# A change to a kernel

A Trainium2 kernel in Tile. Each change is traced through the code before it is run; then its result is given, and at the end why.

## The kernel

This version passes the check below. Parts that the changes do not touch are left out, as marked.

~~~python
import math
from contextlib import ExitStack
import concourse.bass as bass
import concourse.tile as tile
from concourse import mybir
from concourse.masks import make_identity
from concourse._compat import with_exitstack
F32 = mybir.dt.float32
BF16 = mybir.dt.bfloat16
I32 = mybir.dt.int32
AF = mybir.ActivationFunctionType
ALU = mybir.AluOpType
AX = mybir.AxisListType
PSUM = bass.MemoryType.PSUM
P = 128
D = 256
EPS = 1e-5
JH = 13
JC = 9
JS = 6
WC = 384
DI = 512
NG = DI // P
DS = 16
DTR = 16
DA = 64
TOP_P = 0.9
NEG = -1e30
LN15 = math.log(1.5)
SEG = 104
RP0, RPT = 6, 7
TIES = 16
UNDER = 24.0
KC = 416
@with_exitstack
def gnn_kernel(ctx: ExitStack, tc: tile.TileContext, n: int, a: dict, out: bass.AP):
    nc = tc.nc
    nt = -(-n // P)
    npad = nt * P
    consts = ctx.enter_context(tc.tile_pool(name="consts", bufs=1))
    keep = ctx.enter_context(tc.tile_pool(name="keep", bufs=1))
    small = ctx.enter_context(tc.tile_pool(name="small", bufs=4))
    ident = consts.tile([P, P], F32, name="ident")
    make_identity(nc, ident)
    eps_t = consts.tile([P, 1], F32, name="eps_t")
    nc.vector.memset(eps_t, EPS)
    rdeg = consts.tile([P, nt], F32, name="rdeg")
    X = keep.tile([P, nt, D], F32, name="X")
    def load(pool, name):
        t = pool.tile(list(a[name].shape), F32, name=name)
        nc.sync.dma_start(t, a[name])
        return t
    def load_row(pool, name):
        src = a[name]
        t = pool.tile([P, D], F32, name=name)
        nc.sync.dma_start(t, bass.AP(tensor=src.tensor, offset=src.offset, ap=[[0, P], [1, D]]))
        return t
    def rstd_of(dst, var):
        std = small.tile([P, var.shape[1]], F32, name="std")
        nc.scalar.activation(std, var, AF.Sqrt, bias=eps_t)
        nc.vector.reciprocal(dst, std)
    def stats(mv, y):
        st = small.tile([P, 6], F32, name="bnst")
        nc.vector.bn_stats(st, y)
        nc.vector.bn_aggr(mv, st)
    def standardize(dst, y, mean, rstd):
        nc.vector.tensor_scalar(dst, y, mean, rstd, op0=ALU.subtract, op1=ALU.mult)
    def layernorm(dst, y):
        mv = small.tile([P, 2], F32, name="mv")
        stats(mv, y)
        rs = small.tile([P, 1], F32, name="rs")
        rstd_of(rs, mv[:, 1:2])
        standardize(dst, y, mv[:, 0:1], rs)
    def transposed(pool, psum, src, name):
        pt = psum.tile([P, D // P, P], F32, name="ps")
        for k in range(D // P):
            nc.tensor.transpose(pt[:, k, :], src[:, k * P:(k + 1) * P], ident)
        t = pool.tile([P, D // P, P], F32, name=name)
        nc.scalar.copy(t, pt)
        return t
    def aggregate(atp, psum, it, rhs, cols, jh=JH):
        acc = psum.tile([P, cols], F32, name="acc")
        for j0 in range(0, nt, jh):
            m = min(jh, nt - j0)
            at = atp.tile([P, jh, P], F32, name="at")
            nc.sync.dma_start(at[:, :m, :], a["adjT"][it][:, j0:j0 + m, :])
            for j in range(m):
                nc.tensor.matmul(acc, at[:, j, :], rhs[:, j0 + j, :],
                                 start=(j0 + j == 0), stop=(j0 + j == nt - 1))
        return acc
    def attend(pool, psum, w, rhs):
        acc = psum.tile([P, D], F32, name="acc")
        for j0 in range(0, nt, 4):
            m = min(4, nt - j0)
            pt = psum.tile([P, 4, P], F32, name="ps")
            for j in range(m):
                nc.tensor.transpose(pt[:, j, :], w[:, (j0 + j) * P:(j0 + j + 1) * P], ident)
            wt = pool.tile([P, 4, P], F32, name="wt", bufs=3)
            nc.scalar.copy(wt[:, :m, :], pt[:, :m, :])
            for j in range(m):
                nc.tensor.matmul(acc, wt[:, j, :], rhs[:, j0 + j, :],
                                 start=(j0 + j == 0), stop=(j0 + j == nt - 1))
        return acc
    with tc.tile_pool(name="l01", bufs=1) as xpool:
        X0 = xpool.tile([P, nt, D], F32, name="X0")
        with tc.tile_pool(name="l0", bufs=1) as pool, tc.tile_pool(name="l0w", bufs=2) as work, \
                tc.tile_pool(name="l0at", bufs=4) as atp, \
                tc.tile_pool(name="l0p", bufs=2, space=PSUM) as psum:
            xa = pool.tile([P, nt, D + 1], F32, name="xa")
# ... lines 110 to 112 left out
            for it in range(nt):
                xt = work.tile([P, D // P, P], F32, name="xt")
                nc.sync.dma_start(xt, a["xT"][:, :, it * P:(it + 1) * P])
                acc = aggregate(atp, psum, it, xa, D + 1)
                deg = small.tile([P, 1], F32, name="deg")
                nc.vector.tensor_scalar_add(deg, acc[:, D:D + 1], 1.0)
                nc.vector.reciprocal(rdeg[:, it:it + 1], deg)
                m = work.tile([P, D], F32, name="m")
                nc.vector.tensor_scalar_mul(m, acc[:, :D], rdeg[:, it:it + 1])
                mt = transposed(work, psum, m, "mt")
                po = psum.tile([P, D], F32, name="po")
                for k in range(4):
                    nc.tensor.matmul(po, xt[:, k, :] if k < 2 else mt[:, k - 2, :], w0[:, k, :],
                                     start=(k == 0), stop=(k == 3))
                y = work.tile([P, D], F32, name="y")
                nc.vector.tensor_add(y, po, xa[:, it, :D])
                layernorm(X0[:, it, :], y)
        with tc.tile_pool(name="l1b", bufs=1) as wpool, tc.tile_pool(name="l1aw", bufs=2) as cwork, \
                tc.tile_pool(name="l1at", bufs=3) as atp, tc.tile_pool(name="l1c", bufs=2) as ch, \
                tc.tile_pool(name="l1t", bufs=4) as tmp, tc.tile_pool(name="l1s", bufs=3) as work, \
                tc.tile_pool(name="l1p", bufs=2, space=PSUM) as psum, \
                tc.tile_pool(name="l1q", bufs=1, space=PSUM) as cpsum, \
                tc.tile_pool(name="l1y", bufs=1, space=PSUM) as ypsum:
            gw = load(wpool, "gcn_w")
            gb = wpool.tile([1, D], F32, name="gcn_b")
            nc.sync.dma_start(gb, bass.AP(tensor=a["gcn_b"].tensor, offset=a["gcn_b"].offset, ap=[[0, 1], [1, D]]))
            one = wpool.tile([1, P], F32, name="one")
            nc.vector.memset(one, 1.0)
            def by_channel(name):
                t = wpool.tile([P, D // P], F32, name=name)
                nc.sync.dma_start(t, bass.AP(tensor=a[name].tensor, offset=a[name].offset, ap=[[1, P], [P, D // P]]))
                return t
            g1, b1 = by_channel("ln1_g"), by_channel("ln1_b")
            w_in, conv_w, conv_b, w_xp, w_dt, b_dt, d_skip, w_out, A = (
                load(wpool, x) for x in
                ("w_in", "conv_w", "conv_b", "w_xp", "w_dt", "b_dt", "D_skip", "w_out", "A_log"))
            nc.scalar.activation(A, A, AF.Exp)
            nc.vector.tensor_scalar_mul(A, A, -1.0)
            carry = wpool.tile([P, DS, NG], F32, name="carry")
            nc.vector.memset(carry, 0.0)
            last = wpool.tile([P, NG, 3], F32, name="last")
            nc.vector.memset(last, 0.0)
            R = DTR + 2 * DS
            nch = -(-npad // WC)
            hTs = {}
            def scratch(name):
                return tmp.tile([P, NG, 3 + WC], F32, name="t")
            def convolve():
                for it in range(nt):
                    c, i = divmod(it * P, WC)
                    if i == 0:
                        hTs[c] = ch.tile([P, D // P, WC], F32, name="hT")
                    acc = cpsum.tile([P, D], F32, name="acc")
                    for j in range(nt):
                        if j % JC == 0:
                            m = min(JC, nt - j)
                            at = atp.tile([P, JC, P], F32, name="at")
                            nc.sync.dma_start(at[:, :m, :], a["adjT"][it][:, j:j + m, :])
                        nc.tensor.matmul(acc, at[:, j % JC, :], X0[:, j, :], start=(j == 0), stop=(j == nt - 1))
                        if j % JS == JS - 1:
                            yield it
                    m = cwork.tile([P, D], F32, name="m")
                    nc.scalar.copy(m, acc)
                    mt = transposed(cwork, cpsum, m, "mt")
                    po = cpsum.tile([P, D], F32, name="acc")
                    for k in range(2):
                        nc.tensor.matmul(po, mt[:, k, :], gw[:, k, :], start=(k == 0), stop=False)
                    nc.tensor.matmul(po, one, gb, start=False, stop=True)
                    h = cwork.tile([P, D], F32, name="h")
                    nc.scalar.activation(h, po, AF.Relu)
                    mv = small.tile([P, 2], F32, name="mv")
                    stats(mv, h)
                    rs = small.tile([P, 1], F32, name="rs")
                    rstd_of(rs, mv[:, 1:2])
                    standardize(h, h, mv[:, 0:1], rs)
                    pt = cpsum.tile([P, D // P, P], F32, name="ps")
                    for k in range(2):
                        nc.tensor.transpose(pt[:, k, :], h[:, k * P:(k + 1) * P], ident)
                        nc.scalar.activation(hTs[c][:, k, i:i + P], pt[:, k, :], AF.Identity,
                                             scale=g1[:, k:k + 1], bias=b1[:, k:k + 1])
                    yield it + 1
            stream = convolve()
            done = 0
            def pump(steps=1, tiles=0):
                nonlocal done
                while steps > 0 or done < min(tiles, nt):
                    t = next(stream, None)
                    if t is None:
                        return
                    done, steps = t, steps - 1
            def project(c, g, w):
                ps = psum.tile([P, WC], F32, name="ps")
                for k in range(2):
                    nc.tensor.matmul(ps[:, :w], w_in[:, k, g * P:(g + 1) * P], hTs[c][:, k, :w],
                                     start=(k == 0), stop=(k == 1))
                return ps[:, :w]
            def head(c):
                w = min(WC, npad - c * WC)
                xc = scratch("xc")
                nc.vector.tensor_copy(xc[:, :, :3], last)
                u = ch.tile([P, NG, WC], F32, name="u")[:, :, :w]
                for g in range(NG):
                    nc.scalar.copy(xc[:, g, 3:3 + w], project(c, g, w))
                    ug = u[:, g, :]
                    nc.vector.tensor_scalar(ug, xc[:, g, 0:w], conv_w[:, g, 0:1], conv_b[:, g:g + 1],
                                            op0=ALU.mult, op1=ALU.add)
                    for k in range(1, 4):
                        nc.vector.scalar_tensor_tensor(ug, xc[:, g, k:k + w], conv_w[:, g, k:k + 1], ug,
                                                       op0=ALU.mult, op1=ALU.add)
                nc.vector.tensor_copy(last, xc[:, :, w:w + 3])
                nc.scalar.activation(u, u, AF.Silu)
                ps = psum.tile([P, WC], F32, name="ps")
                for g in range(NG):
                    nc.tensor.matmul(ps[:R, :w], w_xp[:, g, :], u[:, g, :],
                                     start=(g == 0), stop=(g == NG - 1))
                dbc = ch.tile([R, WC], F32, name="dbc")
                nc.scalar.copy(dbc[:, :w], ps[:R, :w])
                dt = ch.tile([P, NG, WC], F32, name="dt")[:, :, :w]
                e, e1 = scratch("e")[:, :, :w], scratch("e1")[:, :, :w]
                for g in range(NG):
                    ps = psum.tile([P, WC], F32, name="ps")
                    nc.tensor.matmul(ps[:, :w], w_dt[:, g * P:(g + 1) * P], dbc[:DTR, :w],
                                     start=True, stop=True)
                    nc.scalar.activation(dt[:, g, :], ps[:, :w], AF.Identity, bias=b_dt[:, g:g + 1])
                    nc.scalar.activation(e[:, g, :], ps[:, :w], AF.Abs, bias=b_dt[:, g:g + 1])
                nc.scalar.activation(e, e, AF.Exp, scale=-1.0)
                nc.vector.tensor_scalar_add(e1, e, 1.0)
                nc.vector.scalar_tensor_tensor(e, e1, 1.0, e, op0=ALU.subtract, op1=ALU.subtract)
                nc.scalar.activation(e1, e1, AF.Ln)
                nc.vector.tensor_sub(e1, e1, e)
                nc.vector.scalar_tensor_tensor(dt, dt, 0.0, e1, op0=ALU.max, op1=ALU.add)
                du = ch.tile([P, NG, WC], F32, name="du")[:, :, :w]
                nc.vector.tensor_mul(du, dt, u)
                return u, dbc, dt, du
            def scan(dbc, dt, du, s, ys):
                w = dt.shape[2]
                bc = []
                for r in (DTR + s, DTR + DS + s):
                    ps = psum.tile([P, WC], F32, name="ps")
                    nc.tensor.matmul(ps[:, :w], ident[:R, r:r + 1].to_broadcast([R, P]), dbc[:, :w],
                                     start=True, stop=True)
                    row = work.tile([P, 1, WC], F32, name="row", bufs=4)
                    nc.scalar.copy(row[:, 0, :w], ps[:, :w])
                    bc.append(row[:, :, :w].to_broadcast([P, NG, w]))
                dA = work.tile([P, NG, WC], F32, name="dA", bufs=2)[:, :, :w]
                for g in range(NG):
                    nc.scalar.activation(dA[:, g, :], dt[:, g, :], AF.Exp, scale=A[:, g, s:s + 1])
                h = work.tile([P, NG, WC], F32, name="h")[:, :, :w]
                nc.vector.tensor_mul(h, du, bc[0])
                for g in range(NG):
                    nc.vector.tensor_tensor_scan(h[:, g, :], dA[:, g, :], h[:, g, :], initial=carry[:, s, g:g + 1],
                                                 op0=ALU.mult, op1=ALU.add)
                nc.vector.tensor_copy(carry[:, s, :], h[:, :, w - 1])
                nc.vector.tensor_mul(h, h, bc[1])
                for g in range(NG):
                    nc.tensor.matmul(ys[g][:, :w], ident, h[:, g, :], start=(s == 0), stop=(s == DS - 1))
            def tail(c, u, ys):
                w = u.shape[2]
                sz, y = scratch("sz")[:, :, :w], scratch("y")[:, :, :w]
                for g in range(NG):
                    nc.scalar.activation(sz[:, g, :], project(c, NG + g, w), AF.Silu)
                for g in range(NG):
                    nc.vector.scalar_tensor_tensor(y[:, g, :], u[:, g, :], d_skip[:, g:g + 1], ys[g][:, :w],
                                                   op0=ALU.mult, op1=ALU.add)
                nc.vector.tensor_mul(y, y, sz)
                nt_c = w // P
                xo = cwork.tile([P, WC // P, D], F32, name="xo")
                mv = small.tile([P, WC // P, 2], F32, name="mvc")
                for i in range(nt_c):
                    po = psum.tile([P, WC], F32, name="ps")[:, :D]
                    for g in range(NG):
                        nc.tensor.matmul(po, y[:, g, i * P:(i + 1) * P], w_out[:, g, :],
                                         start=(g == 0), stop=(g == NG - 1))
                    nc.vector.tensor_add(xo[:, i, :], X0[:, c * WC // P + i, :], po)
                    stats(mv[:, i, :], xo[:, i, :])
                rs = small.tile([P, WC // P], F32, name="rsc")
                rstd_of(rs[:, :nt_c], mv[:, :nt_c, 1])
                for i in range(nt_c):
                    nc.gpsimd.tensor_scalar(X[:, c * WC // P + i, :], xo[:, i, :], mv[:, i, 0:1], rs[:, i:i + 1],
                                            op0=ALU.subtract, op1=ALU.mult)
            tw = WC // P
            pump(tiles=tw + 1)
            nxt = head(0)
            for c in range(nch):
                u, dbc, dt, du = nxt
                ys = [ypsum.tile([P, WC], F32, name=f"y{g}") for g in range(NG)]
                for s in range(DS):
                    scan(dbc, dt, du, s, ys)
                    pump()
                    if s == 9 and c + 1 < nch:
                        pump(tiles=(c + 2) * tw)
                        nxt = head(c + 1)
                tail(c, u, ys)
    with tc.tile_pool(name="l2", bufs=1) as pool, tc.tile_pool(name="l2w", bufs=2) as work, \
            tc.tile_pool(name="l2p", bufs=3, space=PSUM) as psum:
        wg = load(pool, "gat_w")
        asr, ads = (load_row(pool, x) for x in ("attn_src", "attn_dst"))
        H = pool.tile([P, nt, D], F32, name="H")
        col = pool.tile([P, nt, 2], F32, name="col")
        src = pool.tile([P, npad], F32, name="src")
        mv_all = pool.tile([P, nt, 2], F32, name="mv_all")
        rs_all = pool.tile([P, nt], F32, name="rs_all")
        for it in range(nt):
            xt = transposed(work, psum, X[:, it, :], "xt")
            po = psum.tile([P, D], F32, name="acc")
            for k in range(2):
                nc.tensor.matmul(po, xt[:, k, :], wg[:, k, :], start=(k == 0), stop=(k == 1))
            nc.scalar.copy(H[:, it, :], po)
            for k, v in enumerate((asr, ads)):
                scr = work.tile([P, D], F32, name="scr")
                nc.vector.scalar_tensor_tensor(scr, H[:, it, :], 1.0, v, op0=ALU.mult, op1=ALU.mult,
                                               accum_out=col[:, it, k:k + 1])
        for j0 in range(0, nt, 4):
            m = min(4, nt - j0)
            pt = psum.tile([P, 4, P], F32, name="ps")
            for j in range(m):
                nc.tensor.transpose(pt[:, j, :], col[:, j0 + j, 0:1].to_broadcast([P, P]), ident)
            nc.scalar.copy(src[:, j0 * P:(j0 + m) * P], pt[:, :m, :].rearrange("p a b -> p (a b)"))
        for it in range(nt):
            ad = work.tile([P, n], F32, name="ad")
            nc.sync.dma_start(ad, a["adj"][it * P:(it + 1) * P, :])
            s = work.tile([P, npad], F32, name="s", bufs=3)
            if npad > n:
                nc.vector.memset(s[:, n:], 0.0)
            sn = s[:, :n]
            nc.scalar.activation(sn, src[:, :n], AF.Identity, bias=col[:, it, 1:2])
            nc.vector.scalar_tensor_tensor(sn, sn, 0.2, sn, op0=ALU.mult, op1=ALU.max)
            nc.vector.scalar_tensor_tensor(sn, ad, 0.0, sn, op0=ALU.is_gt, op1=ALU.mult)
            neg = small.tile([P, 1], F32, name="neg")
            nc.vector.reduce_max(neg, sn, axis=AX.X)
            nc.vector.tensor_scalar_mul(neg, neg, -1.0)
            nc.scalar.activation(sn, sn, AF.Exp, bias=neg)
            den = small.tile([P, 1], F32, name="den")
            nc.vector.scalar_tensor_tensor(sn, ad, 0.0, sn, op0=ALU.is_gt, op1=ALU.mult, accum_out=den)
            nc.vector.tensor_scalar_add(den, den, 1e-8)
            nc.vector.reciprocal(den, den)
            acc = attend(work, psum, s, H)
            o = work.tile([P, D], F32, name="o")
            nc.vector.tensor_scalar_mul(o, acc, den)
            ex = work.tile([P, D], F32, name="ex")
            nc.vector.tensor_scalar_min(ex, o, 0.0)
            nc.scalar.activation(ex, ex, AF.Exp)
            nc.vector.scalar_tensor_tensor(o, o, 0.0, X[:, it, :], op0=ALU.max, op1=ALU.add)
            nc.vector.scalar_tensor_tensor(X[:, it, :], ex, -1.0, o, op0=ALU.add, op1=ALU.add)
            stats(mv_all[:, it, :], X[:, it, :])
        rstd_of(rs_all, mv_all[:, :, 1])
        for it in range(nt):
            standardize(X[:, it, :], X[:, it, :], mv_all[:, it, 0:1], rs_all[:, it:it + 1])
    with tc.tile_pool(name="l3", bufs=1) as pool, tc.tile_pool(name="l3s", bufs=4) as sm:
        w1, u1, u2 = (load(pool, x) for x in ("W1", "U1", "U2"))
        w2 = pool.tile([DA, 2 * DA], F32, name="w2")
        w3 = pool.tile([P, 2, 2 * DA], F32, name="w3")
# ... lines 365 to 369 left out
        pw = pool.tile([P, 23], F32, name="pw")
        for k in range(23):
            nc.vector.memset(pw[:, k:k + 1], 2.0 ** -(k + 1))
        ones = pool.tile([P, 8 * RPT], F32, name="ones")
        nc.vector.memset(ones, 1.0)
        count = pool.tile([P, TIES], F32, name="count")
        for k in range(TIES):
            nc.vector.memset(count[:, k:k + 1], k)
        valid = pool.tile([P, 1], F32, name="valid")
        if npad > n:
            nc.vector.reduce_sum(valid, ident[:, P - (npad - n):], axis=AX.X)
            nc.vector.tensor_scalar(valid, valid, -1.0, 1.0, op0=ALU.mult, op1=ALU.add)
        else:
            nc.vector.memset(valid, 1.0)
        Xa = pool.tile([P, nt, D], F32, name="Xa")
        Xf = pool.tile([P, nt, D], F32, name="Xf")
        nseg = npad // SEG
        def keys(work, psum, xs):
            kT = pool.tile([2 * DA, half], F32, name="kT")
            for it in range(nt):
                xt = transposed(work, psum, xs[:, it, :], "xt")
                pk = psum.tile([2 * DA, P], F32, name="ps")
                for k in range(2):
                    nc.tensor.matmul(pk, w3[:, k, :], xt[:, k, :], start=(k == 0), stop=(k == 1))
                a, j = (0, it) if it * P < half else (DA, it - half // P)
                nc.scalar.copy(kT[a:a + DA, j * P:(j + 1) * P], pk[a:a + DA, :])
            return kT
        def query(work, psum, xs, it):
            xt = transposed(work, psum, xs[:, it, :], "xt")
            p1 = psum.tile([DA, P], F32, name="ps")
            for k in range(2):
                nc.tensor.matmul(p1, w1[:, k, :], xt[:, k, :], start=(k == 0), stop=(k == 1))
            q1 = work.tile([DA, P], F32, name="q1")
            nc.scalar.copy(q1, p1)
            p2 = psum.tile([2 * DA, P], F32, name="ps")
            nc.tensor.matmul(p2, w2, q1, start=True, stop=True)
            q = work.tile([2 * DA, P], F32, name="q")
            nc.scalar.copy(q, p2)
            return q
        def logits(work, psum, xs, kT, it, bufs):
            q = query(work, psum, xs, it)
            e = work.tile([P, npad], F32, name="e", bufs=bufs)
            if npad > n:
                nc.gpsimd.memset(e[:, n:], NEG)
            for c0 in range(0, half, KC):
                for a in (0, DA):
                    c = c0 + (half if a else 0)
                    w = min(KC, n - c)
                    pl = psum.tile([P, 512], F32, name="ps")
                    nc.tensor.matmul(pl[:, :w], q[a:a + DA, :], kT[a:a + DA, c0:c0 + w], start=True, stop=True)
                    nc.scalar.copy(e[:, c:c + w], pl[:, :w])
            return e
        def segment_tops(work, z):
            cand = work.tile([P, nseg * 8], F32, name="cand")
            for s in range(nseg):
                nc.vector.max(cand[:, s * 8:(s + 1) * 8], z[:, s * SEG:(s + 1) * SEG])
            return cand
        def ranked(work, cand, rounds):
            top = work.tile([P, 8 * RPT], F32, name="top")
            for r in range(rounds):
                nc.vector.max(top[:, r * 8:(r + 1) * 8], cand)
                if r + 1 < rounds:
                    nc.vector.match_replace(cand, top[:, r * 8:(r + 1) * 8], cand, NEG)
            return top
        def exponentials(e, mx, total):
            neg = sm.tile([P, 1], F32, name="neg")
            nc.vector.tensor_scalar(neg, mx, -1.0, LN15, op0=ALU.mult, op1=ALU.add)
            nc.scalar.activation(e, e, AF.Exp, bias=neg, accum_out=total)
            return neg
        def crossing(work, v, top, k, base, lim):
            cs = work.tile([P, 8 * RPT], F32, name="cs")
            nc.vector.tensor_tensor_scan(cs[:, :k], ones[:, :k], top[:, :k], initial=base, op0=ALU.mult, op1=ALU.add)
            vs = work.tile([P, 8 * RPT], F32, name="vs")
            nc.vector.scalar_tensor_tensor(vs[:, :k], cs[:, :k], lim, top[:, :k], op0=ALU.is_ge, op1=ALU.mult)
            nc.vector.reduce_max(v, vs[:, :k], axis=AX.X)
            return cs
        def limit(total):
            lim = sm.tile([P, 1], F32, name="lim")
            nc.vector.tensor_scalar_mul(lim, total, TOP_P)
            return lim
        def search_short(work, e, total, v, kept):
            top = ranked(work, segment_tops(work, e), RP0)
            k = 8 * RP0
            neg = exponentials(e, top[:, 0:1], total)
            nc.scalar.activation(top[:, :k], top[:, :k], AF.Exp, bias=neg)
            crossing(work, v, top, k, 0.0, limit(total))
            nc.vector.scalar_tensor_tensor(e, e, v, e, op0=ALU.is_ge, op1=ALU.mult, accum_out=kept)
        def search_long(work, e, total, v, kept):
            m8 = sm.tile([P, 8], F32, name="m8")
            nc.vector.max(m8, e)
            hneg = sm.tile([P, 1], F32, name="hneg")
            nc.vector.tensor_scalar(hneg, m8[:, 0:1], -0.5, LN15 / 2, op0=ALU.mult, op1=ALU.add)
            junk = work.tile([P, npad], BF16, name="ajunk", bufs=1)
            root = sm.tile([P, 1], F32, name="root")
            nc.scalar.activation(junk, e, AF.Exp, bias=hneg, scale=0.5, accum_out=root)
            exponentials(e, m8[:, 0:1], total)
            lim = limit(total)
            def t1(name):
                return sm.tile([P, 1], F32, name=name)
# ... lines 469 to 472 left out
            z = work.tile([P, npad], F32, name="z", bufs=1)
            djunk = work.tile([P, npad], BF16, name="djunk", bufs=1)
            def over(c, m):
                nc.vector.scalar_tensor_tensor(djunk, e, c, e, op0=ALU.is_ge, op1=ALU.mult, accum_out=m)
            m1, m2, sg = t1("m1"), t1("m2"), t1("sg")
            nc.scalar.activation(junk, e, AF.Sign, bias=c1, scale=-1.0, accum_out=sg)
            over(c1, m1)
            rc = t1("rc")
            nc.vector.reciprocal(rc, c1)
            na, k1 = t1("na"), t1("k1")
            nc.vector.tensor_scalar(na, m1, lim, rc, op0=ALU.subtract, op1=ALU.mult)
            nc.vector.tensor_scalar(k1, sg, -0.5, npad / 2, op0=ALU.mult, op1=ALU.add)
            den, nu, p, q = t1("den"), t1("nu"), t1("p"), t1("q")
            nc.vector.tensor_scalar(den, k1, 0.5, UNDER, op0=ALU.mult, op1=ALU.add)
# ... lines 487 to 517 left out
            r, rep = t1("r"), sm.tile([P, TIES], F32, name="rep")
# ... lines 519 to 526 left out
        def normalizer(kept, total):
            rt = sm.tile([P, 1], F32, name="rt")
            nc.vector.reciprocal(rt, total)
            f = sm.tile([P, 1], F32, name="f")
            nc.vector.tensor_scalar(f, kept, rt, 1e-12, op0=ALU.mult, op1=ALU.max)
            nc.vector.reciprocal(f, f)
            nc.vector.tensor_mul(f, f, rt)
            return f
        def attention(work, psum, dst, xs, e, total, kept):
            f = normalizer(kept, total)
            acc = attend(work, psum, e, xs)
            nc.scalar.mul(dst, acc, f)
        def top_p(work, e, total):
            lim = limit(total)
            junk = work.tile([P, n], BF16, name="junk", bufs=1)
            c = sm.tile([P, 1], F32, name="c")
            nc.vector.memset(c, 2.0 ** -7)
            d = sm.tile([P, 1], F32, name="d")
            mass = sm.tile([P, 1], F32, name="mass")
            def over():
                nc.vector.scalar_tensor_tensor(junk, e, c, e, op0=ALU.is_ge, op1=ALU.mult, accum_out=mass)
# ... lines 548 to 552 left out
            bits = sm.tile([P, 23], F32, name="bits")
# ... lines 554 to 560 left out
            ties = sm.tile([P, 1], F32, name="ties")
# ... lines 562 to 565 left out
            r = work.tile([P, n], F32, name="rank", bufs=1)
# ... lines 567 to 569 left out
            kept = sm.tile([P, 1], F32, name="kept")
            nc.vector.scalar_tensor_tensor(e, e, 1.0, r, op0=ALU.mult, op1=ALU.mult, accum_out=kept)
            return kept
        def attention_any(work, psum, dst, xs, kT, it):
            e = logits(work, psum, xs, kT, it, 1)
            m8 = sm.tile([P, 8], F32, name="m8")
            nc.vector.max(m8, e)
            total = sm.tile([P, 1], F32, name="total")
            exponentials(e, m8[:, 0:1], total)
            kept = top_p(work, e[:, :n], total)
            f = normalizer(kept, total)
            acc = attend(work, psum, e, xs)
            nc.scalar.mul(dst, acc, f)
        def diffuse(work, atp, psum, dst, xs, it):
            acc = aggregate(atp, psum, it, xs, D, 9)
            t = work.tile([P, D], F32, name="t")
            nc.vector.tensor_add(t, acc, xs[:, it, :])
            nc.vector.tensor_scalar_mul(dst, t, rdeg[:, it:it + 1])
        def finish(work, psum, it, xf2, xa2):
            pz = psum.tile([P, D], F32, name="acc")
# ... lines 590 to 593 left out
            h = work.tile([P, D], F32, name="h")
# ... lines 595 to 602 left out
        def unresolved(psum, tot_all, v_all, kept_all):
            tol = 4e-6
            a = sm.tile([P, nt], F32, name="fa", bufs=1)
            f1 = sm.tile([P, nt], F32, name="f1", bufs=1)
            f2 = sm.tile([P, nt], F32, name="f2", bufs=1)
# ... lines 608 to 614 left out
            pf = psum.tile([1, nt], F32, name="ps")
            nc.tensor.matmul(pf, ones[:, 0:1], f1, start=True, stop=True)
            fl = pool.tile([1, nt + 1], I32, name="fl")
            nc.vector.tensor_copy(fl[:, :nt], pf)
            s = sm.tile([1, 1], F32, name="fs", bufs=1)
# ... lines 620 to 622 left out
        def sums(name):
            return pool.tile([P, nt], F32, name=name)
        def one_pass(xs, search, step):
            tot_all, v_all, kept_all = sums("tot_all"), sums("v_all"), sums("kept_all")
            with tc.tile_pool(name="l3w", bufs=2) as work, tc.tile_pool(name="l3at", bufs=3) as atp, \
                    tc.tile_pool(name="l3p", bufs=3, space=PSUM) as psum:
                kT = keys(work, psum, xs)
                def ahead(it):
                    e = logits(work, psum, xs, kT, it, 3)
                    search(work, e, tot_all[:, it:it + 1], v_all[:, it:it + 1], kept_all[:, it:it + 1])
                    return e
# ... lines 634 to 641 left out
            with tc.If(bad > 0):
                for it in range(nt):
                    b = nc.values_load(fl[0:1, it:it + 1])
                    with tc.If(b > 0):
                        with tc.tile_pool(name="l3w", bufs=2) as work, tc.tile_pool(name="l3at", bufs=2) as atp, \
                                tc.tile_pool(name="l3p", bufs=3, space=PSUM) as psum:
                            step(it, work, psum, atp, lambda dst: attention_any(work, psum, dst, xs, kT, it), again=True)
        def first(it, work, psum, atp, attend_to, again=False):
            attend_to(Xa[:, it, :])
            if not again:
                diffuse(work, atp, psum, Xf[:, it, :], X, it)
        def second(it, work, psum, atp, attend_to, again=False):
            xa2 = work.tile([P, D], F32, name="xa2")
            attend_to(xa2)
            xf2 = work.tile([P, D], F32, name="xf2")
            diffuse(work, atp, psum, xf2, Xf, it)
            finish(work, psum, it, xf2, xa2)
        one_pass(X, search_short, first)
        one_pass(Xa, search_long, second)
def kernel(**inputs):
# ... lines 662 to 666 left out
    nt = -(-n // P)
    npad = nt * P
    def rows(w):
        return w.reshape(w.shape[0] // P, P, *w.shape[1:]).swapaxes(0, 1)
    x = np.pad(i["x"], ((0, npad - n), (0, 0)))
# ... lines 672 to 705 left out
    aps = {
        k: nc.dram_tensor(f"in_{k}", v.shape, mybir.dt.from_np(v.dtype), kind="ExternalInput").ap()
        for k, v in arrays.items()
    }
    out = nc.dram_tensor("out", (n, D), F32, kind="ExternalOutput").ap()
# ... lines 711 to 715 left out
~~~

## The check

Each version is built for the chip and then run in the instruction-level simulator with its race detector on. The run must end, and the outputs must be finite and agree with the reference within bounds. A version can fail by a data race, a semaphore race, a deadlock, NaN or inf, wrong values, a read of memory that it has not written, or a refusal by the build. The simulator fills memory that was never written with NaN and refuses most reads of bytes that still belong to an earlier tile. Tile gives a tile its slot at its first write; tiles of one tag take their slots in the order in which the code first writes them, while other ready work may be reordered; a deadlock over slots is found when the kernel is built.

## Change 1, to the kernel above

~~~diff
--- before.py
+++ after.py
@@ -17,8 +17,7 @@
 EPS = 1e-5
 JH = 13
 JC = 9
-JS = 6
-WC = 384
+WC = 512
 DI = 512
 NG = DI // P
 DS = 16
@@ -127,10 +126,10 @@
                 y = work.tile([P, D], F32, name="y")
                 nc.vector.tensor_add(y, po, xa[:, it, :D])
                 layernorm(X0[:, it, :], y)
-        with tc.tile_pool(name="l1b", bufs=1) as wpool, tc.tile_pool(name="l1aw", bufs=2) as cwork, \
-                tc.tile_pool(name="l1at", bufs=3) as atp, tc.tile_pool(name="l1c", bufs=2) as ch, \
-                tc.tile_pool(name="l1t", bufs=4) as tmp, tc.tile_pool(name="l1s", bufs=3) as work, \
-                tc.tile_pool(name="l1p", bufs=2, space=PSUM) as psum, \
+        with tc.tile_pool(name="l1b", bufs=1) as wpool, tc.tile_pool(name="l1aw", bufs=1) as cwork, \
+                tc.tile_pool(name="l1at", bufs=2) as atp, tc.tile_pool(name="l1c", bufs=2) as ch, \
+                tc.tile_pool(name="l1t", bufs=3) as tmp, tc.tile_pool(name="l1s", bufs=2) as work, \
+                tc.tile_pool(name="l1p", bufs=3, space=PSUM) as psum, \
                 tc.tile_pool(name="l1q", bufs=1, space=PSUM) as cpsum, \
                 tc.tile_pool(name="l1y", bufs=1, space=PSUM) as ypsum:
             gw = load(wpool, "gcn_w")
@@ -154,43 +153,55 @@
             nc.vector.memset(last, 0.0)
             R = DTR + 2 * DS
             nch = -(-npad // WC)
-            hTs = {}
-            def scratch(name):
+            tw = WC // P
+            hTs, us, szs = {}, {}, {}
+            def scratch():
                 return tmp.tile([P, NG, 3 + WC], F32, name="t")
             def convolve():
+                rest = None
                 for it in range(nt):
-                    c, i = divmod(it * P, WC)
-                    if i == 0:
-                        hTs[c] = ch.tile([P, D // P, WC], F32, name="hT")
-                    acc = cpsum.tile([P, D], F32, name="acc")
+                    cb = cpsum.tile([P, 2, D], F32, name="cb")
+                    acc, tp = cb[:, 0, :], cb[:, 1, :]
                     for j in range(nt):
                         if j % JC == 0:
                             m = min(JC, nt - j)
                             at = atp.tile([P, JC, P], F32, name="at")
                             nc.sync.dma_start(at[:, :m, :], a["adjT"][it][:, j:j + m, :])
                         nc.tensor.matmul(acc, at[:, j % JC, :], X0[:, j, :], start=(j == 0), stop=(j == nt - 1))
-                        if j % JS == JS - 1:
+                        if j % JC == JC - 1:
+                            if rest is not None:
+                                rest()
+                                rest = None
                             yield it
                     m = cwork.tile([P, D], F32, name="m")
                     nc.scalar.copy(m, acc)
-                    mt = transposed(cwork, cpsum, m, "mt")
-                    po = cpsum.tile([P, D], F32, name="acc")
+                    yield it
                     for k in range(2):
-                        nc.tensor.matmul(po, mt[:, k, :], gw[:, k, :], start=(k == 0), stop=False)
-                    nc.tensor.matmul(po, one, gb, start=False, stop=True)
+                        nc.tensor.transpose(tp[:, k * P:(k + 1) * P], m[:, k * P:(k + 1) * P], ident)
+                    mt = cwork.tile([P, D], F32, name="mt")
+                    nc.scalar.copy(mt, tp)
+                    for k in range(2):
+                        nc.tensor.matmul(acc, mt[:, k * P:(k + 1) * P], gw[:, k, :], start=(k == 0), stop=False)
+                    nc.tensor.matmul(acc, one, gb, start=False, stop=True)
                     h = cwork.tile([P, D], F32, name="h")
-                    nc.scalar.activation(h, po, AF.Relu)
+                    nc.scalar.activation(h, acc, AF.Relu)
                     mv = small.tile([P, 2], F32, name="mv")
                     stats(mv, h)
                     rs = small.tile([P, 1], F32, name="rs")
                     rstd_of(rs, mv[:, 1:2])
                     standardize(h, h, mv[:, 0:1], rs)
-                    pt = cpsum.tile([P, D // P, P], F32, name="ps")
-                    for k in range(2):
-                        nc.tensor.transpose(pt[:, k, :], h[:, k * P:(k + 1) * P], ident)
-                        nc.scalar.activation(hTs[c][:, k, i:i + P], pt[:, k, :], AF.Identity,
-                                             scale=g1[:, k:k + 1], bias=b1[:, k:k + 1])
-                    yield it + 1
+                    def rest(it=it, h=h):
+                        c, i = divmod(it * P, WC)
+                        if i == 0:
+                            hTs[c] = ch.tile([P, D // P, WC], F32, name="hT")
+                        pt = psum.tile([P, WC], F32, name="ps")
+                        for k in range(2):
+                            nc.tensor.transpose(pt[:, k * P:(k + 1) * P], h[:, k * P:(k + 1) * P], ident)
+                            nc.scalar.activation(hTs[c][:, k, i:i + P], pt[:, k * P:(k + 1) * P], AF.Identity,
+                                                 scale=g1[:, k:k + 1], bias=b1[:, k:k + 1])
+                    yield it
+                rest()
+                yield nt
             stream = convolve()
             done = 0
             def pump(steps=1, tiles=0):
@@ -208,9 +219,9 @@
                 return ps[:, :w]
             def head(c):
                 w = min(WC, npad - c * WC)
-                xc = scratch("xc")
+                xc = scratch()
                 nc.vector.tensor_copy(xc[:, :, :3], last)
-                u = ch.tile([P, NG, WC], F32, name="u")[:, :, :w]
+                u = us[c] = ch.tile([P, NG, WC], F32, name="u")[:, :, :w]
                 for g in range(NG):
                     nc.scalar.copy(xc[:, g, 3:3 + w], project(c, g, w))
                     ug = u[:, g, :]
@@ -219,90 +230,129 @@
                     for k in range(1, 4):
                         nc.vector.scalar_tensor_tensor(ug, xc[:, g, k:k + w], conv_w[:, g, k:k + 1], ug,
                                                        op0=ALU.mult, op1=ALU.add)
+                    yield None
                 nc.vector.tensor_copy(last, xc[:, :, w:w + 3])
                 nc.scalar.activation(u, u, AF.Silu)
+                yield None
                 ps = psum.tile([P, WC], F32, name="ps")
                 for g in range(NG):
                     nc.tensor.matmul(ps[:R, :w], w_xp[:, g, :], u[:, g, :],
                                      start=(g == 0), stop=(g == NG - 1))
                 dbc = ch.tile([R, WC], F32, name="dbc")
                 nc.scalar.copy(dbc[:, :w], ps[:R, :w])
-                dt = ch.tile([P, NG, WC], F32, name="dt")[:, :, :w]
-                e, e1 = scratch("e")[:, :, :w], scratch("e1")[:, :, :w]
+                yield None
+                v, e, e1 = (scratch()[:, :, :w] for _ in range(3))
                 for g in range(NG):
                     ps = psum.tile([P, WC], F32, name="ps")
                     nc.tensor.matmul(ps[:, :w], w_dt[:, g * P:(g + 1) * P], dbc[:DTR, :w],
                                      start=True, stop=True)
-                    nc.scalar.activation(dt[:, g, :], ps[:, :w], AF.Identity, bias=b_dt[:, g:g + 1])
+                    nc.scalar.activation(v[:, g, :], ps[:, :w], AF.Identity, bias=b_dt[:, g:g + 1])
                     nc.scalar.activation(e[:, g, :], ps[:, :w], AF.Abs, bias=b_dt[:, g:g + 1])
+                yield None
                 nc.scalar.activation(e, e, AF.Exp, scale=-1.0)
                 nc.vector.tensor_scalar_add(e1, e, 1.0)
                 nc.vector.scalar_tensor_tensor(e, e1, 1.0, e, op0=ALU.subtract, op1=ALU.subtract)
                 nc.scalar.activation(e1, e1, AF.Ln)
+                yield None
                 nc.vector.tensor_sub(e1, e1, e)
-                nc.vector.scalar_tensor_tensor(dt, dt, 0.0, e1, op0=ALU.max, op1=ALU.add)
-                du = ch.tile([P, NG, WC], F32, name="du")[:, :, :w]
+                dt = ch.tile([P, NG, WC], F32, name="dt", bufs=1)[:, :, :w]
+                nc.vector.scalar_tensor_tensor(dt, v, 0.0, e1, op0=ALU.max, op1=ALU.add)
+                du = ch.tile([P, NG, WC], F32, name="du", bufs=1)[:, :, :w]
                 nc.vector.tensor_mul(du, dt, u)
-                return u, dbc, dt, du
-            def scan(dbc, dt, du, s, ys):
+                yield dbc, dt, du
+            def gate_input(c):
+                w = us[c].shape[2]
+                sz = szs[c] = ch.tile([P, NG, WC], F32, name="sz", bufs=1)[:, :, :w]
+                for g in range(NG):
+                    nc.scalar.activation(sz[:, g, :], project(c, NG + g, w), AF.Silu)
+            def rows(x, s):
+                dbc, dt, du = x
                 w = dt.shape[2]
                 bc = []
                 for r in (DTR + s, DTR + DS + s):
                     ps = psum.tile([P, WC], F32, name="ps")
                     nc.tensor.matmul(ps[:, :w], ident[:R, r:r + 1].to_broadcast([R, P]), dbc[:, :w],
                                      start=True, stop=True)
-                    row = work.tile([P, 1, WC], F32, name="row", bufs=4)
+                    row = work.tile([P, 1, WC], F32, name="row", bufs=3)
                     nc.scalar.copy(row[:, 0, :w], ps[:, :w])
                     bc.append(row[:, :, :w].to_broadcast([P, NG, w]))
-                dA = work.tile([P, NG, WC], F32, name="dA", bufs=2)[:, :, :w]
+                dA = work.tile([P, NG, WC], F32, name="dA")[:, :, :w]
                 for g in range(NG):
                     nc.scalar.activation(dA[:, g, :], dt[:, g, :], AF.Exp, scale=A[:, g, s:s + 1])
+                return bc, dA
+            def scan(x, s, bc, dA):
+                du = x[2]
+                w = du.shape[2]
+                db = work.tile([P, NG, WC], F32, name="db", bufs=1)[:, :, :w]
+                nc.vector.tensor_mul(db, du, bc[0])
                 h = work.tile([P, NG, WC], F32, name="h")[:, :, :w]
-                nc.vector.tensor_mul(h, du, bc[0])
                 for g in range(NG):
-                    nc.vector.tensor_tensor_scan(h[:, g, :], dA[:, g, :], h[:, g, :], initial=carry[:, s, g:g + 1],
+                    nc.vector.tensor_tensor_scan(h[:, g, :], dA[:, g, :], db[:, g, :], initial=carry[:, s, g:g + 1],
                                                  op0=ALU.mult, op1=ALU.add)
                 nc.vector.tensor_copy(carry[:, s, :], h[:, :, w - 1])
                 nc.vector.tensor_mul(h, h, bc[1])
+                return h
+            def gate(c, ys):
+                u = us[c]
+                w = u.shape[2]
                 for g in range(NG):
-                    nc.tensor.matmul(ys[g][:, :w], ident, h[:, g, :], start=(s == 0), stop=(s == DS - 1))
-            def tail(c, u, ys):
-                w = u.shape[2]
-                sz, y = scratch("sz")[:, :, :w], scratch("y")[:, :, :w]
-                for g in range(NG):
-                    nc.scalar.activation(sz[:, g, :], project(c, NG + g, w), AF.Silu)
-                for g in range(NG):
-                    nc.vector.scalar_tensor_tensor(y[:, g, :], u[:, g, :], d_skip[:, g:g + 1], ys[g][:, :w],
+                    nc.vector.scalar_tensor_tensor(u[:, g, :], u[:, g, :], d_skip[:, g:g + 1], ys[g][:, :w],
                                                    op0=ALU.mult, op1=ALU.add)
-                nc.vector.tensor_mul(y, y, sz)
-                nt_c = w // P
-                xo = cwork.tile([P, WC // P, D], F32, name="xo")
-                mv = small.tile([P, WC // P, 2], F32, name="mvc")
-                for i in range(nt_c):
+                nc.vector.tensor_mul(u, u, szs[c])
+            def back(c):
+                u = us[c]
+                m = u.shape[2] // P
+                mv = small.tile([P, tw, 2], F32, name="mvc")
+                for i in range(m):
+                    it = c * tw + i
                     po = psum.tile([P, WC], F32, name="ps")[:, :D]
                     for g in range(NG):
-                        nc.tensor.matmul(po, y[:, g, i * P:(i + 1) * P], w_out[:, g, :],
+                        nc.tensor.matmul(po, u[:, g, i * P:(i + 1) * P], w_out[:, g, :],
                                          start=(g == 0), stop=(g == NG - 1))
-                    nc.vector.tensor_add(xo[:, i, :], X0[:, c * WC // P + i, :], po)
-                    stats(mv[:, i, :], xo[:, i, :])
-                rs = small.tile([P, WC // P], F32, name="rsc")
-                rstd_of(rs[:, :nt_c], mv[:, :nt_c, 1])
-                for i in range(nt_c):
-                    nc.gpsimd.tensor_scalar(X[:, c * WC // P + i, :], xo[:, i, :], mv[:, i, 0:1], rs[:, i:i + 1],
+                    nc.vector.tensor_add(X[:, it, :], X0[:, it, :], po)
+                    stats(mv[:, i, :], X[:, it, :])
+                rs = small.tile([P, tw], F32, name="rsc")
+                rstd_of(rs[:, :m], mv[:, :m, 1])
+                for i in range(m):
+                    it = c * tw + i
+                    nc.gpsimd.tensor_scalar(X[:, it, :], X[:, it, :], mv[:, i, 0:1], rs[:, i:i + 1],
                                             op0=ALU.subtract, op1=ALU.mult)
-            tw = WC // P
-            pump(tiles=tw + 1)
-            nxt = head(0)
+            pump(tiles=tw)
+            x = None
+            for x in head(0):
+                pump()
+            pump(tiles=tw + 2)
+            nxt = rows(x, 0)
+            ys = None
             for c in range(nch):
-                u, dbc, dt, du = nxt
-                ys = [ypsum.tile([P, WC], F32, name=f"y{g}") for g in range(NG)]
+                w = us[c].shape[2]
+                ahead = None
                 for s in range(DS):
-                    scan(dbc, dt, du, s, ys)
+                    cur = nxt
+                    if s + 1 < DS:
+                        nxt = rows(x, s + 1)
+                    h = scan(x, s, *cur)
+                    if s == 0 and c:
+                        gate(c - 1, ys)
+                    if s == 0:
+                        ys = [ypsum.tile([P, WC], F32, name=f"y{g}") for g in range(NG)]
+                    for g in range(NG):
+                        nc.tensor.matmul(ys[g][:, :w], ident, h[:, g, :], start=(s == 0), stop=(s == DS - 1))
+                    if s == 0 and c:
+                        back(c - 1)
                     pump()
-                    if s == 9 and c + 1 < nch:
-                        pump(tiles=(c + 2) * tw)
-                        nxt = head(c + 1)
-                tail(c, u, ys)
+                    if s == DS - 10:
+                        gate_input(c)
+                    if s >= DS - 9 and c + 1 < nch:
+                        if ahead is None:
+                            pump(steps=0, tiles=(c + 2) * tw)
+                            ahead = head(c + 1)
+                        y = next(ahead)
+                if c + 1 < nch:
+                    x = y
+                    nxt = rows(x, 0)
+            gate(nch - 1, ys)
+            back(nch - 1)
     with tc.tile_pool(name="l2", bufs=1) as pool, tc.tile_pool(name="l2w", bufs=2) as work, \
             tc.tile_pool(name="l2p", bufs=3, space=PSUM) as psum:
         wg = load(pool, "gat_w")
~~~

### Trace

1. The diff, in order:
 - JS goes and WC becomes 512.
 - Pools: cwork 1, atp 2, tmp 3, work 2, psum 3 buffers.
 - `tw` moves up; dicts `us` and `szs` appear.
 - convolve: one PSUM tile "cb" [P,2,D]; `rest` is deferred and takes its transposes from psum "ps"; yields change.
 - head becomes a generator; `v` lives in tag "t"; dt and du have one buffer.
 - gate_input writes "sz". rows uses "row" with 3 buffers and "dA" with 2.
 - scan adds "db" with one buffer.
 - gate updates u in place; back writes X directly.
 - The main loop is software-pipelined.

2. Sizes. SEG=104 dividing npad, two halves of whole tiles and KC=416 point to nt=26, npad=3328. Then nch=ceil(3328/512)=7, and the last chunk has w=256 (tiles 24 and 25). In back, m=2, so `it` is 24 and 25, inside X.

3. PSUM. "ps" is 512 fp32, one bank, times 3. cb is 2*256*4=2048 B, one bank. y0..y3 take four. The sum is 8 banks of 8. Every matmul output is at most 512 columns.

4. SBUF bytes per partition, small tiles rounded to 32.
 - ident, eps, rdeg: 512+32+128=672. X 26624, X0 26624.
 - small: nine tags (deg, std, bnst, mv, rs, mvc, rsc, neg, den), std 128 and the rest 32, times 4: 1536.
 - wpool: 2048+1024+512+64+8192+64+32+768+2048+64+4096+256+256+64=19488.
 - cwork: 3072. atp: 2*4608=9216.
 - ch: hT 8192, u 16384, dbc 4096, dt, du and sz 24576: 53248.
 - tmp: 3*8256=24768 (4*515*4=8240, rounded).
 - work: row 6144, dA 16384, db 8192, h 16384: 47104.
 - Total 212352. The Trainium skill's SBUF page leaves 224-16=208 KiB, 212992. It fits by a few hundred bytes, a thin margin that small reservations of the builder, not visible here, could eat.

5. The cb bank: does the second use of acc destroy anything? The first group closes at j=25 and `copy(m, acc)` reads it. Transposes then write columns 256-511, and `copy(mt, tp)` reads them. `start=(k == 0)` on acc clears bits over the whole bank, not data, as the PSUM page of the Trainium skill states, and no group is open in tp. The matmuls need mt, so they follow that read. The next tile's cb waits for the Relu read. No two groups are open together in this bank.

6. Progress count. Each tile yields four times: j=8, j=17, after m, after `def rest`. rest(it-1) runs at j=8 of tile it, before `yield it`, so done=it means tiles 0..it-1 are in hT. The final `rest()` precedes `yield nt`. h has one buffer: h(it) is written after rest(it-1) was emitted at j=8. `it=it, h=h` binds the right tile.

7. hT with two buffers: can hT[c+2] be wanted before hT[c]'s last reader is emitted? Call step 0 the one giving done=4. rest(t) runs at step 4(t-3). head(0) gives nine pumps, step 9, and `pump(tiles=tw + 2)` adds one, step 10. In chunk 0 the pump at s=6 is step 17, then gate_input(0) reads hT[0]. hT[2] starts at rest(8), step 20. In chunk c these are 17+16c and 20+16c. At c=4: 81 against 84 for rest(24). The last step is 88; later pumps return. The reader always comes first.

8. Is hT[c+1] complete at head(c+1)? At s=7 of chunk c the step is 18+16c, while done=(c+2)*4 needs 16+16c. For c=5, done=26 since step 88. Complete.

9. head's yields: four in the g loop, then Silu, dbc, v/e, Ln, and the tuple: nine. s=7..15 makes nine calls, so y at s=15 is the tuple. In `for x in head(0)` the last x is the tuple too.

10. dt and du, one buffer each. Both are written in the ninth part at s=15. dt's last reader is rows(x,15), emitted at s=14. du's is scan(x,15), emitted at s=15 before `next(ahead)`. Safe. dbc has two buffers, and dbc[c+1] comes at s=12.

11. Tag "t", three slots, four tiles per chunk. First writes run xc, v, e, e1. e1 needs xc's slot, and xc was last read by `tensor_copy(last, ...)` at an earlier part. The next xc needs one of the slots of v, e and e1, last read at s=15 in the previous chunk. No cycle.

12. Tag "row", three slots. rows(s+1) precedes scan(s), so B(s), C(s), B(s+1), C(s+1) are wanted at once. Does C(s+1) block for ever? Its copy waits for B(s), read by `tensor_mul(db, du, bc[0])` of scan(s), emitted later. That multiply needs du, B(s), and db's slot, freed by the scans of s-1. None needs C(s+1), dA(s+1) or a later row. Tile may take other ready work while the copy waits, so the Vector multiply runs and B(s) is released. C(s+1)'s PSUM slot stays held, but two others remain and nothing in that multiply uses PSUM. It costs overlap only.

13. dA with two buffers: dA(s) and dA(s+1) fill them; dA(s+2) is written after scan(s) is emitted. Work "h" with two: h(s+2) waits for the ys matmuls of h(s), already emitted.

14. ys, one buffer per name. At s=0 of chunk c, gate(c-1) reads the old tiles before the new list is made and the first start=True matmul is emitted. A wait on gate closes against szs[c-1], written at s=6 of c-1. sz[c] comes at s=6 of c, after that gate. scan(s=0) does not need ys. Each y has its own bank, so sixteen interleaved groups do not clear each other.

15. u: gate rewrites u[c-1] elementwise at equal addresses, after du was formed. back(c-1) reads it at s=0; u[c+1] takes its slot at s=7. gate(5) uses w=512 from us[5] while the current w is 256, and ys there are the old tiles, full width.

16. Arithmetic: du*row, scan into h, carry from h's last column, then times C is the former recurrence. X = X0+po, normalised in place on GpSimd over SBUF operands only. Tile orders these accesses.

17. Operands: the scan takes SBUF tensors; gate takes one PSUM tensor and u. rest's activation reads PSUM with [P,1] scale and bias, as legal as any. JS has no remaining printed use; kernel's left-out lines cannot be checked here.

18. Weighing. No ordering, slot or value fault was found. The riskiest access is C(s+1)'s row with three slots, closed by `nc.vector.tensor_mul(db, du, bc[0])` depending on nothing behind it. The remaining risks are that cycle at build and the thin SBUF margin. A pass is expected.

Verdict before the run: it passes the check (chance of passing: 83 in 100).

### Result

The version passed the check. It also gave the right result on a Trainium2 chip.

## Why change 1 passed

A near version deadlocked:

~~~text
DeadlockException: Deadlock detected!
Tile v_2803 (needed by I-2806, InstActivation from kernel.py::250) is waiting for a slot of tag 'v' (without tag= or offset=, a tile's tag is its name) of pool 'l1c' (bufs=1); all of that tag's slots are held by v_2066.
Tile ps_2816 (needed by I-2817, InstMatmult from kernel.py::248) is waiting for a slot of tag 'ps' (without tag= or offset=, a tile's tag is its name) of pool 'l1p' (bufs=3); all of that tag's slots are held by ps_2804, ps_2808, ps_2812.
[cut]
~~~

From that version to this one:

~~~diff
--- before.py
+++ after.py
@@ -129,5 +129,5 @@
         with tc.tile_pool(name="l1b", bufs=1) as wpool, tc.tile_pool(name="l1aw", bufs=1) as cwork, \
                 tc.tile_pool(name="l1at", bufs=2) as atp, tc.tile_pool(name="l1c", bufs=2) as ch, \
-                tc.tile_pool(name="l1t", bufs=2) as tmp, tc.tile_pool(name="l1s", bufs=2) as work, \
+                tc.tile_pool(name="l1t", bufs=3) as tmp, tc.tile_pool(name="l1s", bufs=2) as work, \
                 tc.tile_pool(name="l1p", bufs=3, space=PSUM) as psum, \
                 tc.tile_pool(name="l1q", bufs=1, space=PSUM) as cpsum, \
@@ -242,6 +242,5 @@
                 nc.scalar.copy(dbc[:, :w], ps[:R, :w])
                 yield None
-                e, e1 = scratch()[:, :, :w], scratch()[:, :, :w]
-                v = ch.tile([P, NG, WC], F32, name="v", bufs=1)[:, :, :w]
+                v, e, e1 = (scratch()[:, :, :w] for _ in range(3))
                 for g in range(NG):
                     ps = psum.tile([P, WC], F32, name="ps")
@@ -259,6 +258,7 @@
                 dt = ch.tile([P, NG, WC], F32, name="dt", bufs=1)[:, :, :w]
                 nc.vector.scalar_tensor_tensor(dt, v, 0.0, e1, op0=ALU.max, op1=ALU.add)
-                nc.vector.tensor_mul(v, dt, u)
-                yield dbc, dt, v
+                du = ch.tile([P, NG, WC], F32, name="du", bufs=1)[:, :, :w]
+                nc.vector.tensor_mul(du, dt, u)
+                yield dbc, dt, du
             def gate_input(c):
                 w = us[c].shape[2]
~~~

The place most easily broken is the pair `v` and `du` while `head(c + 1)` runs inside chunk c's scans. In the near version the product was written into `v`, with `bufs=1`, and served as `du` until `scan(x, 15, ...)`. The seventh part of `head(c + 1)`, emitted at s=13, writes the new `v`, so it waited for `v_2066`.

Its four g trips fit the message. I-2806 waits for `v_2803`, while `ps_2804`, `ps_2808` and `ps_2812` hold all three "ps" slots and `ps_2816` waits. Likely, since the message is cut, the cycle closes through `rows(x, s + 1)` at s=14. It takes its "ps" tiles after those, `scan` of s=15 needs its rows, and only that scan releases `v_2066`.

Here `v` comes from `v, e, e1 = (scratch()[:, :, :w] for _ in range(3))`, in tag "t" with three slots. No scan reads it. When the new `v` is written, the previous chunk's tenants of "t" are dead and only `xc` is recent. `du` is a separate tile, first written in the ninth part at s=15, after `scan(x, s, *cur)` has been emitted, so its old tenant's last reader does not stand behind it.

The deciding rule comes from the message: a first write waits until a slot of its tag is free. The order of uses comes from the code.

The trace in hindsight. The forecast was right. Step 10 decided it, with step 9's count and step 11: du's last reader is emitted at s=15 before `next(ahead)`, and `v` has its own slot in "t".

Step 14 is false in "sixteen interleaved groups": four accumulation groups are interleaved, one per y bank, each of sixteen matmuls.

Step 18 ranked the "row" slots as riskiest; the near run points to `v` and `du`. The three "ps" slots as a link in a cycle were not traced for the head part.

The result settles the open doubts of steps 4 and 12: the 212352 B sum builds, and three row slots do not deadlock. Step 2 inferred nt=26 from constants, since the size is not printed. Step 17 left the use of JS in `kernel` open, and the run closes it.

To carry over. When the next chunk's preparation is spread over the current chunk's steps, check for each single-buffer tile that the old tile's last reader is emitted before the new first write, and that tiles stalled on it cannot hold every PSUM slot that reader's inputs need.
